# Reordering of the per-tile pipeline of the ViT layer on the tensor, scalar and vector engines, with the key transpose reassigned to another PSUM bank and long products split into parts

A Trainium2 kernel in raw Bass, reviewed for correctness before it was run.

## The reference

~~~python
import numpy as np
import jax
import jax.numpy as jnp
def _softmax(x, axis=-1):
    return jax.nn.softmax(x, axis=axis)
def _gelu(x):
    return jax.nn.gelu(x, approximate=True)
def _silu(x):
    return jax.nn.silu(x)
def _sigmoid(x):
    return jax.nn.sigmoid(x)
def _layernorm(x, axis=-1, eps=1e-05):
    m = jnp.mean(x, axis=axis, keepdims=True)
    v = jnp.var(x, axis=axis, keepdims=True)
    return (x - m) / jnp.sqrt(v + eps)
def _scatter_add(tgt, idx, src, axis=0):
    return tgt.at[idx].add(src)
def _segment_sum(src, seg, n):
    return jax.ops.segment_sum(src, seg, n)
kernel_name = 'mk_vit_tower_d1_tok_img4096_r4_4be77d'
def setup_inputs(seed: int=0):
    np.random.seed(seed)
    _w = jnp.asarray
    def _rec_inputs():
        import jax
        import jax.numpy as jnp
        _rk = jax.random.key(seed)
        x = -0.0043416 + 0.998921 * jax.random.normal(jax.random.fold_in(_rk, 1), (64, 64, 64, 2), jnp.float32)
        return x
    x = _rec_inputs()
    def _L0_tok_setup():
        import jax, jax.numpy as jnp
        import numpy as np
        H, N, CH = (64, 64, 1)
        key = jax.random.key(seed)
        k1, k2, k3 = jax.random.split(key, 3)
        A_abslog = jnp.log(jax.random.uniform(k1, (H, N), dtype=jnp.float32, minval=0.5, maxval=0.999))
        A_phase = jax.random.uniform(k2, (H, N), dtype=jnp.float32, minval=-np.pi, maxval=np.pi)
        C = jax.random.normal(k3, (CH, H, N, 2), dtype=jnp.float32)
        return {'A_abslog': A_abslog, 'A_phase': A_phase, 'C': C, 'L': 1024}
    _L0_tok_all = _L0_tok_setup()
    _L0_tok_in = {k: v for k, v in _L0_tok_all.items() if k in ('A_abslog', 'A_phase')}
    del _L0_tok_all
    def _L0_attn_setup():
        import math
        import jax, jax.numpy as jnp
        import numpy as np
        NUM_HEADS = 32
        HIDDEN = 1024
        HEAD_DIM = HIDDEN // NUM_HEADS
        NEG_INF = -1e+30
        def _alibi_slopes(n: int) -> jnp.ndarray:
            cp2 = 2 ** math.floor(math.log2(n))
            base = 2.0 ** (-2.0 ** (-(math.log2(cp2) - 3)))
            slopes = base ** np.arange(1, cp2 + 1, dtype=np.float64)
            if cp2 != n:
                extra_base = 2.0 ** (-2.0 ** (-(math.log2(2 * cp2) - 3)))
                rem = min(cp2, n - cp2)
                extra = extra_base ** np.arange(1, 1 + 2 * rem, 2, dtype=np.float64)
                slopes = np.concatenate([slopes, extra])
            return jnp.asarray(slopes, dtype=jnp.float32)
        key = jax.random.key(seed)
        k1, k2, k3 = jax.random.split(key, 3)
        B, S = (2, 512)
        hidden_states = jax.random.normal(k1, (B, S, HIDDEN), dtype=jnp.float32)
        Wqkv = jax.random.normal(k2, (HIDDEN, NUM_HEADS * HEAD_DIM + 2 * HEAD_DIM), dtype=jnp.float32) * 0.02
        Wo = jax.random.normal(k3, (HIDDEN, HIDDEN), dtype=jnp.float32) * 0.02
        return {'hidden_states': hidden_states, 'Wqkv': Wqkv, 'Wo': Wo}
    _L0_attn_all = _L0_attn_setup()
    _L0_attn_in = {k: v for k, v in _L0_attn_all.items() if k in ('Wqkv', 'Wo')}
    del _L0_attn_all
    def _L0_ffn_setup():
        import jax, jax.numpy as jnp
        import numpy as np
        IN_F = 1024
        OUT_F = 1024
        RANK = 8
        NUM_EXPERTS = 64
        TOP_K = 16
        ROUTER_DIM = 16
        ALPHA = 32
        SCALING = ALPHA / TOP_K
        BOTTLENECK = NUM_EXPERTS * RANK
        key = jax.random.key(seed)
        ks = jax.random.split(key, 5)
        x = jax.random.normal(ks[0], (4, 1024, IN_F), dtype=jnp.float32)
        bound_a = float(np.sqrt(6.0 / IN_F))
        A_w = jax.random.uniform(ks[1], (BOTTLENECK, IN_F), jnp.float32, -bound_a, bound_a)
        B_w = jax.random.normal(ks[2], (OUT_F, BOTTLENECK), dtype=jnp.float32) * 0.02
        Wq_w = jax.random.normal(ks[3], (ROUTER_DIM, IN_F), dtype=jnp.float32) * 0.02
        keys = jax.random.normal(ks[4], (NUM_EXPERTS, ROUTER_DIM), dtype=jnp.float32) * 0.01
        return {'x': x, 'A_w': A_w, 'B_w': B_w, 'Wq_w': Wq_w, 'keys': keys}
    _L0_ffn_all = _L0_ffn_setup()
    _L0_ffn_in = {k: v for k, v in _L0_ffn_all.items() if k in ('A_w', 'B_w', 'Wq_w', 'keys')}
    del _L0_ffn_all
    return {'x': x, 'L0_tok_A_abslog': _L0_tok_in['A_abslog'], 'L0_tok_A_phase': _L0_tok_in['A_phase'], 'L0_attn_Wqkv': _L0_attn_in['Wqkv'], 'L0_attn_Wo': _L0_attn_in['Wo'], 'L0_ffn_A_w': _L0_ffn_in['A_w'], 'L0_ffn_B_w': _L0_ffn_in['B_w'], 'L0_ffn_Wq_w': _L0_ffn_in['Wq_w'], 'L0_ffn_keys': _L0_ffn_in['keys']}
def reference(x, L0_tok_A_abslog, L0_tok_A_phase, L0_attn_Wqkv, L0_attn_Wo, L0_ffn_A_w, L0_ffn_B_w, L0_ffn_Wq_w, L0_ffn_keys):
    import jax
    import jax.numpy as jnp
    def _L0_tok_ref(A_abslog, A_phase, C, L):
        import jax, jax.numpy as jnp
        import numpy as np
        H, N, CH = (64, 64, 1)
        A = jnp.exp(A_abslog + 1j * A_phase)
        dtA = jnp.log(A)
        Cc = C[..., 0] + 1j * C[..., 1]
        Cc = Cc * (A - 1.0) / dtA
        t = jnp.arange(L, dtype=jnp.float32)
        K = jnp.exp(dtA[:, :, None] * t)
        K = jnp.einsum('chn,hnl->chl', Cc, K)
        return 2.0 * K.real
    def _L0_attn_ref(hidden_states, Wqkv, Wo):
        import math
        import jax, jax.numpy as jnp
        import numpy as np
        NUM_HEADS = 32
        HIDDEN = 1024
        HEAD_DIM = HIDDEN // NUM_HEADS
        NEG_INF = -1e+30
        def _alibi_slopes(n: int) -> jnp.ndarray:
            cp2 = 2 ** math.floor(math.log2(n))
            base = 2.0 ** (-2.0 ** (-(math.log2(cp2) - 3)))
            slopes = base ** np.arange(1, cp2 + 1, dtype=np.float64)
            if cp2 != n:
                extra_base = 2.0 ** (-2.0 ** (-(math.log2(2 * cp2) - 3)))
                rem = min(cp2, n - cp2)
                extra = extra_base ** np.arange(1, 1 + 2 * rem, 2, dtype=np.float64)
                slopes = np.concatenate([slopes, extra])
            return jnp.asarray(slopes, dtype=jnp.float32)
        B, S, H = hidden_states.shape
        nH, d = (NUM_HEADS, HEAD_DIM)
        scale = d ** (-0.5)
        qkv = hidden_states @ Wqkv
        q = qkv[..., :nH * d].reshape(B, S, nH, d)
        k = qkv[..., nH * d:nH * d + d]
        v = qkv[..., nH * d + d:]
        scores = jnp.einsum('bqhd,bkd->bhqk', q, k) * scale
        pos_q = jnp.arange(S)[:, None]
        pos_k = jnp.arange(S)[None, :]
        slopes = _alibi_slopes(nH)
        alibi = slopes[:, None, None] * (pos_k - pos_q).astype(jnp.float32)
        causal = pos_k <= pos_q
        scores = jnp.where(causal[None, None], scores + alibi[None], NEG_INF)
        probs = jax.nn.softmax(scores, axis=-1)
        attn = jnp.einsum('bhqk,bkd->bqhd', probs, v).reshape(B, S, H)
        return attn @ Wo
    def _L0_ffn_ref(x, A_w, B_w, Wq_w, keys):
        import jax, jax.numpy as jnp
        import numpy as np
        IN_F = 1024
        OUT_F = 1024
        RANK = 8
        NUM_EXPERTS = 64
        TOP_K = 16
        ROUTER_DIM = 16
        ALPHA = 32
        SCALING = ALPHA / TOP_K
        BOTTLENECK = NUM_EXPERTS * RANK
        q = jnp.einsum('bsd,rd->bsr', x, Wq_w)
        scores = jnp.einsum('bsr,er->bse', q, keys)
        top_vals, top_idx = jax.lax.top_k(scores, TOP_K)
        top_w = jax.nn.softmax(top_vals, axis=-1)
        gate = jnp.sum(jax.nn.one_hot(top_idx, NUM_EXPERTS, dtype=top_w.dtype) * top_w[..., None], axis=-2)
        z = jnp.einsum('bsd,nd->bsn', x, A_w)
        z = z.reshape(*z.shape[:-1], NUM_EXPERTS, RANK)
        z_gated = (z * gate[..., None]).reshape(*z.shape[:-2], BOTTLENECK)
        out = jnp.einsum('bsn,on->bso', z_gated, B_w) * SCALING
        return out
    h = _L0_tok_ref(L0_tok_A_abslog, L0_tok_A_phase, x, 1024)
    h = h + _L0_attn_ref(_layernorm(h, axis=-1), L0_attn_Wqkv, L0_attn_Wo)
    h = h + _L0_ffn_ref(_layernorm(h, axis=-1), L0_ffn_A_w, L0_ffn_B_w, L0_ffn_Wq_w, L0_ffn_keys)
    return h
_drawn_inputs = setup_inputs
def setup_inputs(seed=0):
    import zlib
    import numpy as np
    out = dict(_drawn_inputs(seed))
    spreads = {}
    factors = {}
    for name, (base, spread) in spreads.items():
        noise = np.random.default_rng([zlib.crc32(name.encode()), seed]).standard_normal(out[name].shape)
        drawn = base * np.exp(spread * noise) if base else spread * noise
        out[name] = jnp.asarray(drawn.astype(out[name].dtype))
    for name, factor in factors.items():
        out[name] = (out[name] * factor).astype(out[name].dtype)
    return out
~~~

## The kernel before

This version passed the check below.

Parts that the change does not touch are left out, as marked.

~~~python
import math
from contextlib import ExitStack
import numpy as np
import concourse.bass as bass
from concourse import mybir
F32 = mybir.dt.float32
F16 = mybir.dt.float16
I32 = mybir.dt.int32
ALU = mybir.AluOpType
ACT = mybir.ActivationFunctionType
AX = mybir.AxisListType.X
RMAX = bass.bass_isa.ReduceOp.max
P = 128
BATCH, SEQ, HID = 64, 64, 1024
MODES = 64
HEADS, DH = 32, 32
NE, RANK, TOPK, RDIM = 64, 8, 16, 16
BOT = NE * RANK
KT = HID // P
ZT = BOT // P
TILES = BATCH * SEQ // P
EPS = 1e-5
SOFT_SCALE = DH ** -0.5
FFN_SCALE = 32 / TOPK
HALF = 512
NQ, NA, NB = 4, 16, 16
TK = NA + NB + NQ
HC = 4
CHUNKS = SEQ // HC
MID = 4
ROUND = 12582912.0
TWO_PI_HI = 6.28125
TWO_PI_LO = 2 * math.pi - TWO_PI_HI
PI_SAFE = 3.1415925
TAKEN = -3.0e38
FIRST, LAST = -1, TILES + 1
STEADY = (3, TILES - 2)
def has(part, i):
    lo, hi = {"next": (-1, TILES - 2), "attn": (0, TILES - 1), "proj": (1, TILES), "ffn": (2, TILES + 1)}[part]
    return lo <= i <= hi
BANKS = {
    "turn": [("x2_0", "ffn"), ("x2_1", "ffn"), ("kT", "attn"), ("qT_0", "attn"), ("qT_1", "attn"),
             ("zT", "ffn"), ("x1_0", "next"), ("x1_1", "next")],
    "wide0": [("q_0", "attn"), ("z", "ffn"), ("f_1", "ffn"), ("o_1", "proj")],
    "wide1": [("q_1", "attn"), ("f_0", "ffn"), ("o_0", "proj")],
    "small": [("kv", "attn"), ("r", "ffn")],
    "sc0": [("s_0", "attn"), ("p_0", "attn"), ("a_0", "attn")],
    "sc1": [("s_1", "attn"), ("p_1", "attn"), ("a_1", "attn")],
    "sc2": [("s_2", "attn"), ("p_2", "attn")],
    "sc3": [("s_3", "attn"), ("p_3", "attn")],
}
BANK_OF = {user: bank for bank, users in BANKS.items() for user, _ in users}
def uses_before(user, i):
    users = BANKS[BANK_OF[user]]
    at = [u for u, _ in users].index(user)
    if not isinstance(i, int):
        return (i - STEADY[0]) * len(users) + uses_before(user, STEADY[0])
    return (sum(has(part, j) for j in range(FIRST, i) for _, part in users)
            + sum(has(part, i) for _, part in users[:at]))
def wait(eng, sem, value):
    if isinstance(value, int) and value <= 0:
        return
    eng.wait_ge(sem, value)
def steps(eng, body):
    for i in range(FIRST, STEADY[0]):
        body(i, lambda part, i=i: has(part, i))
    with eng.Fori(STEADY[0], STEADY[1]) as i:
        body(i, lambda part: True)
    for i in range(STEADY[1], LAST + 1):
        body(i, lambda part, i=i: has(part, i))
def vit_layer(nc, x, abslog, phase, wqkv, wo, aw, bw, wq, keys,
              ident_c, alibi_c, times_c, turns_c, out):
    ctx = ExitStack()
    with ctx:
        def sb(name, shape, dt=F32):
            return ctx.enter_context(nc.sbuf_tensor(name, shape, dt))
        def sem(name):
            return ctx.enter_context(nc.semaphore(name))
        h_dram = nc.dram_tensor("h_rows", [BATCH * SEQ, HID], F32, kind="Internal").ap()
        QKV = HID + 2 * DH
        wqkv_s = sb("wqkv_s", [P, 2, KT, QKV], F16)
        wa_s = sb("wa_s", [P, 2, KT, BOT], F16)
        wr_s = sb("wr_s", [P, 2, KT, NE], F16)
        wb_s = sb("wb_s", [P, 2, ZT, HID], F16)
        stage = sb("stage", [P, KT * QKV])
        ident = sb("ident", [P, P])
        scales = sb("scales", [P, 5, 8])
# ... lines 88 to 91 left out
        QW, OW, AW, BW, RW = range(5)
        ARENA = 25800
        arena = sb("arena", [P, ARENA])
        top = [0]
        def take(cols, dt=F32, rows=P):
            at = top[0]
            n = cols if dt == F32 else (cols + 1) // 2
# ... lines 99 to 110 left out
        RW_ = NA * NB
        DW_ = NQ * BATCH
# ... lines 113 to 149 left out
        ps = ctx.enter_context(nc.psum_tensor("ps", [P, 8, HALF], F32))
# ... lines 151 to 203 left out
        NPREP = 2 * KT + 1
        HI = [("x2_0", "ffn"), ("x2_1", "ffn"), ("zT", "ffn"), ("x1_0", "next"), ("x1_1", "next"),
              ("a_0", "attn"), ("a_1", "attn")]
        def hi_after(user, i):
# ... lines 208 to 210 left out
            return (sum(has(part, j) for j in range(FIRST, i) for _, part in HI)
                    + sum(has(part, i) for _, part in HI[:at + 1]))
        def filled(eng, user, i):
            wait(eng, full[BANK_OF[user]], uses_before(user, i) + 1)
        def emptied(eng, user, i):
            wait(eng, free[BANK_OF[user]], uses_before(user, i) + 1)
        def take_bank(eng, user, i):
            wait(eng, free[BANK_OF[user]], uses_before(user, i))
        def phase1_over(eng):
            eng.wait_ge(krow_ready, SEQ)
# ... lines 221 to 226 left out
        def _(sp):
            for dst, src in ((ident[:, :], ident_c), (al_s, abslog), (ph_s, phase)):
                sp.dma_start(dst, src).then_inc(const_in, 16)
            for dst, src in ((times, times_c), (turns, turns_c)):
                sp.dma_start(dst, src).then_inc(tab_in, 16)
            sp.dma_start(keys_s[0:NE, :], keys).then_inc(const_in, 16)
            sp.dma_start(wq_s[:, :], wq).then_inc(const_in, 16)
            x_v = x.rearrange("c h n t -> c (h n t)")
# ... lines 235 to 258 left out
            phase1_over(sp)
            sp.dma_start(alibi, alibi_c).then_inc(alibi_in, 16)
            def load(dst, tile, done):
                sp.dma_start(dst, h_dram[bass.ds(tile * P, P), :]).then_inc(done, 16)
            load(h_in, 0, h_loaded)
            def step(i, on):
# ... lines 265 to 282 left out
        def _(pe):
            eye = ident[:, :]
            pe.wait_ge(const_in, 16 * 5)
            for src, at in ((al_s, 0), (ph_s, 1)):
                for half in range(2):
                    mm = pe.matmul(ps[half * 64:half * 64 + 64, at, 0:SEQ], src, ident[0:SEQ, 0:SEQ],
                                   start=True, stop=True)
            mm.then_inc(poles_T, 1)
            pe.matmul(ps[0:RDIM, 2, 0:NE], keys_s[0:NE, :], ident[0:NE, 0:NE],
                      start=True, stop=True).then_inc(keys_T, 1)
            pe.wait_ge(tabs_ready, 1)
            def chunk_turn(n, j, b):
# ... lines 295 to 298 left out
                for t in range(2):
                    for h in range(HC):
                        for half in range(2):
                            mm = pe.matmul(ps[half * 64:half * 64 + 64, b, (t * HC + h) * 64:(t * HC + h + 1) * 64],
                                           v[:, h, t, :], ident[0:BATCH, 0:BATCH], start=True, stop=True)
                mm.then_inc(xT_ready, 1)
            def chunk_contract(n, b):
                wait(pe, r_ready, n + 1)
                wait(pe, d_ready, n + 1)
                for h in range(HC):
                    wait(pe, krow_ready, HC * (n - 1) + h + 1)
                    for q in range(2):
                        mm = pe.matmul(ps[:, 4 + h, q * RW_:(q + 1) * RW_],
                                       d_full[b][:, h * DW_ + q * P:h * DW_ + (q + 1) * P],
                                       r_full[b][:, h * RW_:(h + 1) * RW_], start=True, stop=True)
                    mm.then_inc(k_ready, 1)
            for b in range(2):
                chunk_turn(b, 0, b)
            chunk_contract(0, 0)
            chunk_turn(2, 1, 0)
            chunk_contract(1, 1)
            chunk_turn(3, 1, 1)
            with pe.Fori(1, CHUNKS // 2 - 1) as j:
                for b in range(2):
                    chunk_contract(2 * j + b, b)
                    chunk_turn(2 * j + b + 2, j + 1, b)
            for b in range(2):
                chunk_contract(CHUNKS - 2 + b, b)
            pe.wait_ge(krow_ready, SEQ)
            PASSES = ((0, 0), (0, 1), (1, 0))
            def product(dst, xt, w, ktiles, cols):
                n = 0
                for k in range(ktiles):
                    for s in (0, 1):
                        for ws in ((0, 1) if s == 0 else (0,)):
                            mm = pe.matmul(dst, xt[:, s, k, :], w[:, ws, k, cols],
                                           start=(n == 0), stop=(n == 3 * ktiles - 1))
                            n += 1
                return mm
            def fill(user, i, mm):
                mm.then_inc(full[BANK_OF[user]], 1)
            def turn(user, i, src, k0, nk):
                take_bank(pe, user, i)
                for k in range(nk):
                    mm = pe.transpose(bank["turn"][:, k * P:(k + 1) * P],
                                      src[:, (k0 + k) * P:(k0 + k + 1) * P], eye)
                fill(user, i, mm)
            def prepare_ffn_weights():
                n = 0
                pe.wait_ge(wscale, 4)
                take_bank(pe, "s_0", 2)
                for src, groups, per in ((0, KT, ZT), (ZT * HID, ZT, KT)):
                    for g in range(groups):
                        for part in range(per // 4):
                            wait(pe, prep_free, n)
                            for m in range(4):
                                mi = part * 4 + m
                                w = stage[:, src + mi * groups * P + g * P:src + mi * groups * P + (g + 1) * P]
                                mm = pe.transpose(bank["sc0"][:, m * P:(m + 1) * P], w, eye)
                            mm.then_inc(prep_full, 1)
                            n += 1
                pe.wait_ge(keys_Ts, 1)
                pe.wait_ge(prep_free, n)
                for k in range(KT):
                    mm = pe.matmul(bank["sc0"][:, k * NE:(k + 1) * NE], wq_s[:, k * P:(k + 1) * P], keysT_s[:, :],
                                   start=True, stop=True)
                mm.then_inc(prep_full, 1)
                pe.wait_ge(prep_free, NPREP)
            def step(i, on):
                if isinstance(i, int) and i == 0:
                    pe.wait_ge(w_lo, 1)
                    pe.wait_ge(blocks_zero, 1)
                if isinstance(i, int) and i == 2:
                    prepare_ffn_weights()
                if on("attn"):
                    emptied(pe, "x1_1", i - 1)
                    take_bank(pe, "kv", i)
                    fill("kv", i, product(bank["small"][:, 0:2 * DH], x1T, wqkv_s, KT, slice(HID, QKV)))
                if on("ffn"):
                    wait(pe, xn2_ready, i - 1)
                    turn("x2_0", i, xn2, 0, 4)
                if on("attn"):
                    take_bank(pe, "q_0", i)
                    fill("q_0", i, product(bank["wide0"], x1T, wqkv_s, KT, slice(0, HALF)))
                if on("ffn"):
                    turn("x2_1", i, xn2, 4, 4)
                if on("attn"):
                    take_bank(pe, "q_1", i)
                    fill("q_1", i, product(bank["wide1"], x1T, wqkv_s, KT, slice(HALF, HID)))
                    wait(pe, keys_copied, i + 1)
                    turn("kT", i, k_rep, 0, 1)
                    emptied(pe, "q_0", i)
                    turn("qT_0", i, q_row, 0, 4)
                if on("ffn"):
                    emptied(pe, "x2_1", i)
                    take_bank(pe, "z", i)
                    fill("z", i, product(bank["wide0"], x2T, wa_s, KT, slice(0, BOT)))
                if on("attn"):
                    emptied(pe, "q_1", i)
                    turn("qT_1", i, q_row, 4, 4)
                if on("ffn"):
                    take_bank(pe, "r", i)
                    fill("r", i, product(bank["small"][:, 0:NE], x2T, wr_s, KT, slice(0, NE)))
                if on("attn"):
                    for n in range(4):
                        take_bank(pe, f"s_{n}", i)
                        emptied(pe, f"qT_{n // 2}", i)
                        for g in range(2):
                            for b in range(2):
                                mm = pe.matmul(bank[f"sc{n}"][b * 64:(b + 1) * 64, g * 256:(g + 1) * 256],
                                               qT[:, 2 * n + g, b * 64:(b + 1) * 64],
                                               k_blk[:, b, :, :].rearrange("p j k -> p (j k)"),
                                               start=True, stop=True)
                        fill(f"s_{n}", i, mm)
                if on("ffn"):
                    emptied(pe, "z", i)
                    turn("zT", i, zg, 0, ZT)
                    emptied(pe, "zT", i)
                    take_bank(pe, "f_0", i)
                    fill("f_0", i, product(bank["wide1"], zT, wb_s, ZT, slice(0, HALF)))
                if on("next"):
                    wait(pe, xn1_ready, i + 2)
                    turn("x1_0", i, xn1, 0, 4)
                if on("ffn"):
                    take_bank(pe, "f_1", i)
                    fill("f_1", i, product(bank["wide0"], zT, wb_s, ZT, slice(HALF, HID)))
                if on("next"):
                    turn("x1_1", i, xn1, 4, 4)
                if on("proj"):
                    if isinstance(i, int) and i == 1:
                        pe.wait_ge(w_lo, 2)
                    emptied(pe, "a_1", i - 1)
                    take_bank(pe, "o_0", i)
                    fill("o_0", i, product(bank["wide1"], attT, wo_s, KT, slice(0, HALF)))
                    take_bank(pe, "o_1", i)
                    fill("o_1", i, product(bank["wide0"], attT, wo_s, KT, slice(HALF, HID)))
                if on("attn"):
                    for u in range(4):
                        wait(pe, probs_ready, 4 * i + u + 1)
                        take_bank(pe, f"p_{u}", i)
                        for m in range(4):
                            mm = pe.transpose(bank[f"sc{u}"][:, m * P:(m + 1) * P],
                                              probs[:, (4 * u + m) * P:(4 * u + m + 1) * P], eye)
                        fill(f"p_{u}", i, mm)
                    for u in range(4):
                        emptied(pe, f"p_{u}", i)
                        if u == 0:
                            emptied(pe, "kv", i)
                        for m in range(4):
                            pair = 4 * u + m
                            chunk = (pair // 2) % 4
                            for b in range(2):
                                mm = pe.matmul(bank[f"sc{u // 2}"][(pair % 2) * 64:(pair % 2) * 64 + 64,
                                                                   chunk * P + b * 64:chunk * P + (b + 1) * 64],
                                               v_blk[:, b, :], pT[:, pair, b * 64:(b + 1) * 64],
                                               start=True, stop=True)
                        if u % 2 == 1:
                            fill(f"a_{u // 2}", i, mm)
            steps(pe, step)
        @block.scalar
        def _(act):
            cp = ACT.Copy
            act.wait_ge(keys_T, 1)
            act.activation(keysT_s[:, :], ps[0:RDIM, 2, 0:NE], cp).then_inc(keys_Ts, 1)
            for v in range(2):
                act.wait_ge(arg_ready, v + 1)
# ... lines 465 to 467 left out
            def chunk(n, j, b):
                if not (isinstance(j, int) and j == 0):
                    act.wait_ge(k_stored[b], 64 * j)
                for h in range(HC):
                    wait(act, k_ready, HC * n + h + 1)
                    act.activation(krow[b][:, h * HALF:(h + 1) * HALF], ps[:, 4 + h, :], cp).then_inc(krow_ready, 1)
            def split_loaded(w, src, dst):
                act.wait_ge(wscale, w + 1)
                act.activation(src, src, cp, scale=scales[:, w, 4:5]).then_inc(w_scaled, 1)
                act.wait_ge(w_scaled, w + 1)
                act.activation(dst, src, cp).then_inc(w_hi, 1)
            for b in range(2):
                chunk(b, 0, b)
            with act.Fori(1, MID) as j:
                for b in range(2):
                    chunk(2 * j + b, j, b)
            split_loaded(QW, stage[:, :].rearrange("p (k n) -> p k n", k=KT), wqkv_s[:, 0, :, :])
            with act.Fori(MID, CHUNKS // 2) as j:
                for b in range(2):
                    chunk(2 * j + b, j, b)
            phase1_over(act)
            def prepare_ffn_weights():
                n = 0
                for w, groups, per, dst in ((AW, KT, ZT, wa_s), (BW, ZT, KT, wb_s)):
                    for g in range(groups):
                        for part in range(per // 4):
                            act.wait_ge(prep_full, n + 1)
                            act.activation(dst[:, 0, g, part * HALF:(part + 1) * HALF], bank["sc0"], cp,
                                           scale=scales[:, w, 4:5]).then_inc(prep_hi, 1)
                            n += 1
                act.wait_ge(wscale, 5)
                act.activation(wr_s[:, 0, :, :].rearrange("p k e -> p (k e)"), bank["sc0"], cp,
                               scale=scales[:, RW, 4:5]).then_inc(prep_hi, 1)
            def hi(user, i, dst):
                filled(act, user, i)
                act.activation(dst, bank[BANK_OF[user]], cp).then_inc(hi_done, 1)
            def evac(user, i, dst):
                filled(act, user, i)
                act.activation(dst, bank[BANK_OF[user]], cp).then_inc(free[BANK_OF[user]], 1)
            def halves(t, k0, nk):
                return t[:, 0, k0:k0 + nk, :].rearrange("p k t -> p (k t)")
            def step(i, on):
                if isinstance(i, int) and i == 2:
                    prepare_ffn_weights()
                if on("attn"):
                    filled(act, "kv", i)
                    act.activation(k_rep.rearrange("p (j d) -> p j d", j=4),
                                   bank["small"][:, 0:DH].unsqueeze(1).broadcast_to([P, 4, DH]),
                                   cp).then_inc(keys_copied, 1)
                    for b in range(2):
                        for m in range(2):
                            ins = act.activation(v_blk[m * 64:(m + 1) * 64, b, m * DH:(m + 1) * DH],
                                                 bank["small"][b * 64:(b + 1) * 64, DH:2 * DH], cp)
                    ins.then_inc(free["small"], 1)
                if on("ffn"):
                    hi("x2_0", i, halves(x2T, 0, 4))
                if on("attn"):
                    evac("q_0", i, q_row[:, 0:HALF])
                if on("ffn"):
                    hi("x2_1", i, halves(x2T, 4, 4))
                if on("attn"):
                    evac("q_1", i, q_row[:, HALF:HID])
                    filled(act, "kT", i)
                    for j in range(4):
                        rows = slice(j * 32, j * 32 + 32)
                        ins = act.activation(k_blk[rows, :, j, :],
                                             bank["turn"][rows, 0:P].rearrange("p (b k) -> p b k", b=2), cp)
                    ins.then_inc(free["turn"], 1)
                    evac("qT_0", i, qT[:, 0:4, :].rearrange("p g t -> p (g t)"))
                    evac("qT_1", i, qT[:, 4:8, :].rearrange("p g t -> p (g t)"))
                if on("ffn"):
                    wait(act, route, 8 * (i - 2) + 6)
                    act.activation(r_exp, r_exp, ACT.Exp).then_inc(route_exp, 1)
                    filled(act, "zT", i)
                    act.activation(halves(zT, 0, ZT), bank["turn"], cp).then_inc(hi_done, 1)
                if on("next"):
                    hi("x1_0", i, halves(x1T, 0, 4))
                    hi("x1_1", i, halves(x1T, 4, 4))
                if on("attn"):
                    for n in range(2):
                        wait(act, shifted, 2 * i + n + 1)
                        v = probs[:, n * 1024:(n + 1) * 1024]
                        act.activation(v, v, ACT.Exp).then_inc(exps_done, 1)
                    for u in range(4):
                        evac(f"p_{u}", i, pT[:, 4 * u:4 * u + 4, :].rearrange("p u t -> p (u t)"))
                    for u in range(2):
                        hi(f"a_{u}", i, halves(attT, 4 * u, 4))
                if isinstance(i, int) and i == 0:
                    split_loaded(OW, stage[:, 0:KT * HID].rearrange("p (k n) -> p k n", k=KT), wo_s[:, 0, :, :])
            steps(act, step)
        @block.gpsimd
        def _(pool):
            cnt = [0]
            def link(ins):
                cnt[0] += 1
                ins.then_inc(pool2, 1)
                pool.wait_ge(pool2, cnt[0])
            def scale_of_all(w):
                pool.wait_ge(wmax, w + 1)
                pool.partition_all_reduce(scales[:, w, 1:2], scales[:, w, 0:1], P, RMAX).then_inc(wmax_all, 1)
            def chunk(n, j, b):
                wait(pool, r_parts_ready, n + 1)
                wait(pool, k_ready, HC * (n - 1))
                pool.tensor_tensor(r_full[b], r_part[b][0], r_part[b][1], ALU.add).then_inc(r_ready, 1)
                wait(pool, d_parts_ready, n + 1)
                pool.tensor_tensor(d_full[b], d_part[b][0], d_part[b][1], ALU.add).then_inc(d_ready, 1)
            def lo_part(w, src, dst, hi_):
                pool.wait_ge(w_hi, w + 1)
                pool.tensor_tensor(dst, src, hi_, ALU.subtract).then_inc(w_lo, 1)
            for b in range(2):
                chunk(b, 0, b)
# ... lines 579 to 594 left out
            def rstd(l, n):
                done, v, base = rsd[l], rs[:, l, :], 6 * (n)
                wait(pool, mv_ready[l], n + 1)
                apart(pool)
                pool.tensor_scalar(v[:, 0:1], mv[:, l, 1:2], EPS, None, ALU.add).then_inc(done, 1)
                pool.wait_ge(done, base + 1)
                pool.tensor_tensor(v[:, 1:2], v[:, 0:1], half_neg, ALU.pow).then_inc(done, 1)
# ... lines 602 to 606 left out
                apart(pool)
                pool.tensor_scalar(v[:, 4:5], v[:, 3:4], -0.5, 1.5, ALU.mult, ALU.add).then_inc(done, 1)
                pool.wait_ge(done, base + 5)
                pool.tensor_tensor(v[:, 5:6], v[:, 1:2], v[:, 4:5], ALU.mult).then_inc(done, 1)
# ... lines 611 to 632 left out
        def _(dve):
            cnt = [0]
            def link(ins):
                cnt[0] += 1
                ins.then_inc(dve1, 1)
                dve.wait_ge(dve1, cnt[0])
            def wrap(dst, src, n_):
                link(dve.tensor_scalar(n_, src, 1 / (2 * math.pi), ROUND, ALU.mult, ALU.add))
                link(dve.tensor_scalar(n_, n_, ROUND, None, ALU.subtract))
# ... lines 642 to 687 left out
            def chunk(n, j, b):
                hs = bass.ds(n * HC, HC)
                wait(dve, r_ready, n - 1)
                for v in range(2):
                    alpha = vtab[v][:, hs, 0:NA].unsqueeze(3).broadcast_to([P, HC, NA, NB])
                    beta = vtab[v][:, hs, NA:NA + NB].unsqueeze(2).broadcast_to([P, HC, NA, NB])
                    ins = dve.tensor_tensor(r_part[b][v].rearrange("p (h a b) -> p h a b", h=HC, a=NA),
                                            alpha, beta, ALU.mult)
                ins.then_inc(r_parts_ready, 1)
                wait(dve, d_ready, n - 1)
                wait(dve, xT_ready, n + 1)
                for v in range(2):
                    xs = ps[:, b, v * HC * 64:(v + 1) * HC * 64].rearrange("p (h c) -> p h c", h=HC)
                    ins = dve.tensor_tensor(d_part[b][v].rearrange("p (h q c) -> p h q c", h=HC, q=NQ),
                                            xs.unsqueeze(2).broadcast_to([P, HC, NQ, BATCH]),
                                            gtab[v][:, hs, :].unsqueeze(3).broadcast_to([P, HC, NQ, BATCH]), ALU.mult)
                ins.then_inc(d_parts_ready, 1)
            def weight_max(w, view):
                dve.tensor_reduce(scales[:, w, 0:1], view, AX, ALU.max, apply_absolute_value=True).then_inc(wmax, 1)
            def weight_scale(w):
                dve.wait_ge(wmax_all, w + 1)
# ... lines 709 to 727 left out
            inv = [scales[:, w, 5:6] for w in range(5)]
            c_score, c_proj, c_ffn = (consts[:, k:k + 1] for k in range(3))
            link(dve.scalar_tensor_tensor(c_score, inv[QW], SOFT_SCALE, inv[QW], ALU.mult, ALU.mult))
            def prepare_ffn_weights():
                n = 0
                for w, groups, per, dst in ((AW, KT, ZT, wa_s), (BW, ZT, KT, wb_s)):
                    for g in range(groups):
                        for part in range(per // 4):
                            cols = slice(part * HALF, (part + 1) * HALF)
                            dve.wait_ge(prep_hi, n + 1)
                            dve.scalar_tensor_tensor(dst[:, 1, g, cols], bank["sc0"], scales[:, w, 4:5],
                                                     dst[:, 0, g, cols], ALU.mult, ALU.subtract).then_inc(prep_free, 1)
                            n += 1
                dve.wait_ge(prep_full, NPREP)
                weight_max(RW, bank["sc0"])
                weight_scale(RW)
                dve.wait_ge(prep_hi, NPREP)
                dve.scalar_tensor_tensor(wr_s[:, 1, :, :].rearrange("p k e -> p (k e)"), bank["sc0"], scales[:, RW, 4:5],
                                         wr_s[:, 0, :, :].rearrange("p k e -> p (k e)"),
                                         ALU.mult, ALU.subtract).then_inc(prep_free, 1)
            def lo(user, i, t, k0, nk):
                wait(dve, hi_done, hi_after(user, i))
                dve.tensor_tensor(t[:, 1, k0:k0 + nk, :].rearrange("p k t -> p (k t)"), bank[BANK_OF[user]],
                                  t[:, 0, k0:k0 + nk, :].rearrange("p k t -> p (k t)"),
                                  ALU.subtract).then_inc(free[BANK_OF[user]], 1)
            def norm_stats(l, src, n):
                for k in range(2):
                    dve.bn_stats(bn[:, l, 6 * k:6 * k + 6], src[:, k * HALF:(k + 1) * HALF]).then_inc(stats1, 1)
                wait(dve, stats1, 2 * (n + 1))
                apart(dve)
                dve.bn_aggr(mv[:, l, :], bn[:, l, :]).then_inc(mv_ready[l], 1)
            def normalise(l, src, dst, n, done):
                wait(dve, rsd[l], 6 * (n + 1))
                dve.tensor_scalar(dst, src, mv[:, l, 0:1], rs[:, l, 5:6], ALU.subtract, ALU.mult).then_inc(done, 1)
            def step(i, on):
                if isinstance(i, int) and i == 2:
                    prepare_ffn_weights()
                if on("ffn"):
                    lo("x2_0", i, x2T, 0, 4)
                    lo("x2_1", i, x2T, 4, 4)
                if on("next"):
                    wait(dve, h_loaded, 16 * (i + 2))
                    norm_stats(0, h_in, i + 1)
                if on("ffn"):
                    t = i - 2
                    filled(dve, "r", i)
                    base = 8 * t
                    dve.tensor_scalar(r_sc, bank["small"][:, 0:NE], inv[RW], None, ALU.mult).then_inc(free["small"], 1)
                    emptied(dve, "r", i)
                    apart(dve)
                    dve.max(m8a, r_sc).then_inc(route, 1)
                    wait(dve, route, base + 1)
                    apart(dve)
                    dve.match_replace(r_w1, m8a, r_sc, TAKEN).then_inc(route, 1)
                    wait(dve, route, base + 2)
                    apart(dve)
                    dve.max(m8b, r_w1).then_inc(route, 1)
                    wait(dve, route, base + 3)
                    apart(dve)
                    dve.match_replace(r_w2, m8b, r_w1, TAKEN).then_inc(route, 1)
                    wait(dve, route, base + 4)
                    dve.tensor_scalar(r_sel, r_w2, TAKEN, None, ALU.is_equal).then_inc(route, 1)
                    dve.tensor_scalar(r_exp, r_sc, m8a[:, 0:1], None, ALU.subtract).then_inc(route, 1)
                    wait(dve, route_exp, t + 1)
                    dve.scalar_tensor_tensor(r_gate, r_exp, 1.0, r_sel, ALU.mult, ALU.mult,
                                             accum_out=r_one[:, 0:1]).then_inc(route, 1)
                    wait(dve, route, base + 7)
                    dve.reciprocal(r_one[:, 1:2], r_one[:, 0:1]).then_inc(route, 1)
                    wait(dve, route, base + 8)
                    filled(dve, "z", i)
                    dve.scalar_tensor_tensor(zg.rearrange("p (e r) -> p e r", r=RANK),
                                             bank["wide0"].rearrange("p (e r) -> p e r", r=RANK), r_one[:, 1:2],
                                             r_gate.unsqueeze(2).broadcast_to([P, NE, RANK]),
                                             ALU.mult, ALU.mult).then_inc(free["wide0"], 1)
                if on("next"):
                    normalise(0, h_in, xn1, i + 1, xn1_ready)
                if on("attn"):
                    if isinstance(i, int) and i == 0:
                        dve.wait_ge(alibi_in, 16)
                    for n in range(4):
                        filled(dve, f"s_{n}", i)
                        cols = slice(n * HALF, (n + 1) * HALF)
                        dve.scalar_tensor_tensor(probs[:, cols], bank[f"sc{n}"], c_score, alibi[:, cols],
                                                 ALU.mult, ALU.add).then_inc(free[f"sc{n}"], 1)
                if on("ffn"):
                    lo("zT", i, zT, 0, ZT)
                p3 = probs.rearrange("p (h k) -> p h k", h=HEADS)
                if on("attn"):
                    emptied(dve, "s_3", i)
                    dve.tensor_reduce(smax, p3, AX, ALU.max).then_inc(max_ready, 1)
                if on("next"):
                    lo("x1_0", i, x1T, 0, 4)
                def result(n, user):
                    filled(dve, user, i)
                    cols = slice(n * HALF, (n + 1) * HALF)
                    dve.scalar_tensor_tensor(h_out[:, cols], bank[BANK_OF[user]], c_ffn, h_mid[:, cols],
                                             ALU.mult, ALU.add).then_inc(free[BANK_OF[user]], 1)
                if on("ffn"):
                    wait(dve, out_stored, 16 * (i - 2))
                    result(0, "f_0")
                if on("attn"):
                    wait(dve, max_ready, i + 1)
                    for n in range(2):
                        hh = slice(n * 16, (n + 1) * 16)
                        dve.tensor_tensor(p3[:, hh, :], p3[:, hh, :],
                                          smax[:, hh].unsqueeze(2).broadcast_to([P, 16, SEQ]),
                                          ALU.subtract).then_inc(shifted, 1)
                if on("next"):
                    lo("x1_1", i, x1T, 4, 4)
                if on("ffn"):
                    result(1, "f_1")
                if on("attn"):
                    wait(dve, exps_done, 2 * (i + 1))
                    dve.tensor_reduce(ssum, p3, AX, ALU.add).then_inc(sums, 1)
                    wait(dve, sums, 2 * i + 1)
                    dve.reciprocal(srec, ssum).then_inc(sums, 1)
                    wait(dve, sums, 2 * i + 2)
                    for n in range(4):
                        hh = slice(n * 8, (n + 1) * 8)
                        dve.tensor_tensor(p3[:, hh, :], p3[:, hh, :],
                                          srec[:, hh].unsqueeze(2).broadcast_to([P, 8, SEQ]),
                                          ALU.mult).then_inc(probs_ready, 1)
                if on("proj"):
                    wait(dve, hres_loaded, 16 * i)
                    for n, user in ((0, "o_0"), (1, "o_1")):
                        filled(dve, user, i)
                        cols = slice(n * HALF, (n + 1) * HALF)
                        dve.scalar_tensor_tensor(h_mid[:, cols], bank[BANK_OF[user]], c_proj, h_res[:, cols],
                                                 ALU.mult, ALU.add).then_inc(free[BANK_OF[user]], 1)
                        emptied(dve, user, i)
                        dve.bn_stats(bn[:, 1, 6 * n:6 * n + 6], h_mid[:, cols]).then_inc(stats2, 1)
                    wait(dve, stats2, 2 * i)
                    apart(dve)
# ... lines 861 to 901 left out
_INS = ["x", "L0_tok_A_abslog", "L0_tok_A_phase", "L0_attn_Wqkv", "L0_attn_Wo",
        "L0_ffn_A_w", "L0_ffn_B_w", "L0_ffn_Wq_w", "L0_ffn_keys"]
def kernel(**inputs):
# ... lines 905 to 908 left out
    for name, a in [(n, inputs[n]) for n in _INS] + list(_constants().items()):
        a = np.ascontiguousarray(a)
        arrays[f"in_{name}"] = a
        args.append(nc.dram_tensor(f"in_{name}", a.shape, mybir.dt.from_np(a.dtype), kind="ExternalInput").ap())
    out = nc.dram_tensor("out_rows", [BATCH * SEQ, HID], F32, kind="ExternalOutput").ap()
# ... lines 914 to 917 left out
~~~

## The change

The change aims to keep the tensor engine busy by filling waits with independent work. Long products (`q_1`, `z`, `f_0`, `f_1`) are cut with `product_part`, so transposes into the `turn` bank can run between their pieces. The key transpose `kT` moves to the `small` bank, which shortens the `turn` chain, and `r` is computed before `z` so that routing starts earlier. The scalar and vector engines are reordered to match, with layer-norm statistics and `xn1` produced earlier and the scores handled two at a time around `zT`.

~~~diff
--- before.py
+++ after.py
@@ -38,13 +38,13 @@
 def has(part, i):
     lo, hi = {"next": (-1, TILES - 2), "attn": (0, TILES - 1), "proj": (1, TILES), "ffn": (2, TILES + 1)}[part]
     return lo <= i <= hi
 BANKS = {
-    "turn": [("x2_0", "ffn"), ("x2_1", "ffn"), ("kT", "attn"), ("qT_0", "attn"), ("qT_1", "attn"),
+    "turn": [("x2_0", "ffn"), ("x2_1", "ffn"), ("qT_0", "attn"), ("qT_1", "attn"),
              ("zT", "ffn"), ("x1_0", "next"), ("x1_1", "next")],
     "wide0": [("q_0", "attn"), ("z", "ffn"), ("f_1", "ffn"), ("o_1", "proj")],
     "wide1": [("q_1", "attn"), ("f_0", "ffn"), ("o_0", "proj")],
-    "small": [("kv", "attn"), ("r", "ffn")],
+    "small": [("kv", "attn"), ("kT", "attn"), ("r", "ffn")],
     "sc0": [("s_0", "attn"), ("p_0", "attn"), ("a_0", "attn")],
     "sc1": [("s_1", "attn"), ("p_1", "attn"), ("a_1", "attn")],
     "sc2": [("s_2", "attn"), ("p_2", "attn")],
     "sc3": [("s_3", "attn"), ("p_3", "attn")],
@@ -326,22 +326,21 @@
                 chunk_contract(CHUNKS - 2 + b, b)
             pe.wait_ge(krow_ready, SEQ)
             PASSES = ((0, 0), (0, 1), (1, 0))
             def product(dst, xt, w, ktiles, cols):
-                n = 0
-                for k in range(ktiles):
-                    for s in (0, 1):
-                        for ws in ((0, 1) if s == 0 else (0,)):
-                            mm = pe.matmul(dst, xt[:, s, k, :], w[:, ws, k, cols],
-                                           start=(n == 0), stop=(n == 3 * ktiles - 1))
-                            n += 1
+                return product_part(dst, xt, w, ktiles, cols, 0, ktiles)
+            def product_part(dst, xt, w, ktiles, cols, k0, k1):
+                for k in range(k0, k1):
+                    for n, (s, ws) in enumerate(PASSES):
+                        mm = pe.matmul(dst, xt[:, s, k, :], w[:, ws, k, cols],
+                                       start=(k == 0 and n == 0), stop=(k == ktiles - 1 and n == 2))
                 return mm
             def fill(user, i, mm):
                 mm.then_inc(full[BANK_OF[user]], 1)
             def turn(user, i, src, k0, nk):
                 take_bank(pe, user, i)
                 for k in range(nk):
-                    mm = pe.transpose(bank["turn"][:, k * P:(k + 1) * P],
+                    mm = pe.transpose(bank[BANK_OF[user]][:, k * P:(k + 1) * P],
                                       src[:, (k0 + k) * P:(k0 + k + 1) * P], eye)
                 fill(user, i, mm)
             def prepare_ffn_weights():
                 n = 0
@@ -373,58 +372,75 @@
                 if on("attn"):
                     emptied(pe, "x1_1", i - 1)
                     take_bank(pe, "kv", i)
                     fill("kv", i, product(bank["small"][:, 0:2 * DH], x1T, wqkv_s, KT, slice(HID, QKV)))
+                if on("attn"):
+                    take_bank(pe, "q_0", i)
+                    fill("q_0", i, product(bank["wide0"], x1T, wqkv_s, KT, slice(0, HALF)))
+                    wait(pe, keys_copied, i + 1)
+                    turn("kT", i, k_rep, 0, 1)
                 if on("ffn"):
                     wait(pe, xn2_ready, i - 1)
                     turn("x2_0", i, xn2, 0, 4)
                 if on("attn"):
-                    take_bank(pe, "q_0", i)
-                    fill("q_0", i, product(bank["wide0"], x1T, wqkv_s, KT, slice(0, HALF)))
+                    take_bank(pe, "q_1", i)
+                    product_part(bank["wide1"], x1T, wqkv_s, KT, slice(HALF, HID), 0, 4)
                 if on("ffn"):
                     turn("x2_1", i, xn2, 4, 4)
                 if on("attn"):
-                    take_bank(pe, "q_1", i)
-                    fill("q_1", i, product(bank["wide1"], x1T, wqkv_s, KT, slice(HALF, HID)))
-                    wait(pe, keys_copied, i + 1)
-                    turn("kT", i, k_rep, 0, 1)
+                    fill("q_1", i, product_part(bank["wide1"], x1T, wqkv_s, KT, slice(HALF, HID), 4, KT))
+                if on("ffn"):
+                    emptied(pe, "x2_1", i)
+                    take_bank(pe, "r", i)
+                    fill("r", i, product(bank["small"][:, 0:NE], x2T, wr_s, KT, slice(0, NE)))
+                    take_bank(pe, "z", i)
+                    product_part(bank["wide0"], x2T, wa_s, KT, slice(0, BOT), 0, 3)
+                if on("attn"):
                     emptied(pe, "q_0", i)
                     turn("qT_0", i, q_row, 0, 4)
                 if on("ffn"):
-                    emptied(pe, "x2_1", i)
-                    take_bank(pe, "z", i)
-                    fill("z", i, product(bank["wide0"], x2T, wa_s, KT, slice(0, BOT)))
+                    product_part(bank["wide0"], x2T, wa_s, KT, slice(0, BOT), 3, 6)
                 if on("attn"):
                     emptied(pe, "q_1", i)
                     turn("qT_1", i, q_row, 4, 4)
                 if on("ffn"):
-                    take_bank(pe, "r", i)
-                    fill("r", i, product(bank["small"][:, 0:NE], x2T, wr_s, KT, slice(0, NE)))
-                if on("attn"):
-                    for n in range(4):
-                        take_bank(pe, f"s_{n}", i)
-                        emptied(pe, f"qT_{n // 2}", i)
-                        for g in range(2):
-                            for b in range(2):
-                                mm = pe.matmul(bank[f"sc{n}"][b * 64:(b + 1) * 64, g * 256:(g + 1) * 256],
-                                               qT[:, 2 * n + g, b * 64:(b + 1) * 64],
-                                               k_blk[:, b, :, :].rearrange("p j k -> p (j k)"),
-                                               start=True, stop=True)
-                        fill(f"s_{n}", i, mm)
+                    fill("z", i, product_part(bank["wide0"], x2T, wa_s, KT, slice(0, BOT), 6, KT))
+                def scores(n):
+                    take_bank(pe, f"s_{n}", i)
+                    emptied(pe, f"qT_{n // 2}", i)
+                    if n == 0:
+                        emptied(pe, "kT", i)
+                    for g in range(2):
+                        for b in range(2):
+                            mm = pe.matmul(bank[f"sc{n}"][b * 64:(b + 1) * 64, g * 256:(g + 1) * 256],
+                                           qT[:, 2 * n + g, b * 64:(b + 1) * 64],
+                                           k_blk[:, b, :, :].rearrange("p j k -> p (j k)"),
+                                           start=True, stop=True)
+                    fill(f"s_{n}", i, mm)
+                if on("attn"):
+                    scores(0)
+                    scores(1)
                 if on("ffn"):
                     emptied(pe, "z", i)
                     turn("zT", i, zg, 0, ZT)
+                if on("attn"):
+                    scores(2)
+                    scores(3)
+                if on("ffn"):
                     emptied(pe, "zT", i)
                     take_bank(pe, "f_0", i)
-                    fill("f_0", i, product(bank["wide1"], zT, wb_s, ZT, slice(0, HALF)))
+                    product_part(bank["wide1"], zT, wb_s, ZT, slice(0, HALF), 0, 2)
                 if on("next"):
                     wait(pe, xn1_ready, i + 2)
                     turn("x1_0", i, xn1, 0, 4)
                 if on("ffn"):
+                    fill("f_0", i, product_part(bank["wide1"], zT, wb_s, ZT, slice(0, HALF), 2, ZT))
                     take_bank(pe, "f_1", i)
-                    fill("f_1", i, product(bank["wide0"], zT, wb_s, ZT, slice(HALF, HID)))
+                    product_part(bank["wide0"], zT, wb_s, ZT, slice(HALF, HID), 0, 2)
                 if on("next"):
                     turn("x1_1", i, xn1, 4, 4)
+                if on("ffn"):
+                    fill("f_1", i, product_part(bank["wide0"], zT, wb_s, ZT, slice(HALF, HID), 2, ZT))
                 if on("proj"):
                     if isinstance(i, int) and i == 1:
                         pe.wait_ge(w_lo, 2)
                     emptied(pe, "a_1", i - 1)
@@ -518,27 +534,27 @@
                         for m in range(2):
                             ins = act.activation(v_blk[m * 64:(m + 1) * 64, b, m * DH:(m + 1) * DH],
                                                  bank["small"][b * 64:(b + 1) * 64, DH:2 * DH], cp)
                     ins.then_inc(free["small"], 1)
-                if on("ffn"):
-                    hi("x2_0", i, halves(x2T, 0, 4))
-                if on("attn"):
                     evac("q_0", i, q_row[:, 0:HALF])
-                if on("ffn"):
-                    hi("x2_1", i, halves(x2T, 4, 4))
-                if on("attn"):
-                    evac("q_1", i, q_row[:, HALF:HID])
                     filled(act, "kT", i)
                     for j in range(4):
                         rows = slice(j * 32, j * 32 + 32)
                         ins = act.activation(k_blk[rows, :, j, :],
-                                             bank["turn"][rows, 0:P].rearrange("p (b k) -> p b k", b=2), cp)
-                    ins.then_inc(free["turn"], 1)
+                                             bank["small"][rows, 0:P].rearrange("p (b k) -> p b k", b=2), cp)
+                    ins.then_inc(free["small"], 1)
+                if on("ffn"):
+                    hi("x2_0", i, halves(x2T, 0, 4))
+                    hi("x2_1", i, halves(x2T, 4, 4))
+                if on("attn"):
+                    evac("q_1", i, q_row[:, HALF:HID])
                     evac("qT_0", i, qT[:, 0:4, :].rearrange("p g t -> p (g t)"))
-                    evac("qT_1", i, qT[:, 4:8, :].rearrange("p g t -> p (g t)"))
                 if on("ffn"):
                     wait(act, route, 8 * (i - 2) + 6)
                     act.activation(r_exp, r_exp, ACT.Exp).then_inc(route_exp, 1)
+                if on("attn"):
+                    evac("qT_1", i, qT[:, 4:8, :].rearrange("p g t -> p (g t)"))
+                if on("ffn"):
                     filled(act, "zT", i)
                     act.activation(halves(zT, 0, ZT), bank["turn"], cp).then_inc(hi_done, 1)
                 if on("next"):
                     hi("x1_0", i, halves(x1T, 0, 4))
@@ -761,14 +777,16 @@
                 dve.tensor_scalar(dst, src, mv[:, l, 0:1], rs[:, l, 5:6], ALU.subtract, ALU.mult).then_inc(done, 1)
             def step(i, on):
                 if isinstance(i, int) and i == 2:
                     prepare_ffn_weights()
+                if on("next"):
+                    wait(dve, h_loaded, 16 * (i + 2))
+                    norm_stats(0, h_in, i + 1)
                 if on("ffn"):
                     lo("x2_0", i, x2T, 0, 4)
                     lo("x2_1", i, x2T, 4, 4)
                 if on("next"):
-                    wait(dve, h_loaded, 16 * (i + 2))
-                    norm_stats(0, h_in, i + 1)
+                    normalise(0, h_in, xn1, i + 1, xn1_ready)
                 if on("ffn"):
                     t = i - 2
                     filled(dve, "r", i)
                     base = 8 * t
@@ -798,20 +816,23 @@
                     dve.scalar_tensor_tensor(zg.rearrange("p (e r) -> p e r", r=RANK),
                                              bank["wide0"].rearrange("p (e r) -> p e r", r=RANK), r_one[:, 1:2],
                                              r_gate.unsqueeze(2).broadcast_to([P, NE, RANK]),
                                              ALU.mult, ALU.mult).then_inc(free["wide0"], 1)
-                if on("next"):
-                    normalise(0, h_in, xn1, i + 1, xn1_ready)
+                def biased(n):
+                    filled(dve, f"s_{n}", i)
+                    cols = slice(n * HALF, (n + 1) * HALF)
+                    dve.scalar_tensor_tensor(probs[:, cols], bank[f"sc{n}"], c_score, alibi[:, cols],
+                                             ALU.mult, ALU.add).then_inc(free[f"sc{n}"], 1)
                 if on("attn"):
                     if isinstance(i, int) and i == 0:
                         dve.wait_ge(alibi_in, 16)
-                    for n in range(4):
-                        filled(dve, f"s_{n}", i)
-                        cols = slice(n * HALF, (n + 1) * HALF)
-                        dve.scalar_tensor_tensor(probs[:, cols], bank[f"sc{n}"], c_score, alibi[:, cols],
-                                                 ALU.mult, ALU.add).then_inc(free[f"sc{n}"], 1)
+                    biased(0)
+                    biased(1)
                 if on("ffn"):
                     lo("zT", i, zT, 0, ZT)
+                if on("attn"):
+                    biased(2)
+                    biased(3)
                 p3 = probs.rearrange("p (h k) -> p h k", h=HEADS)
                 if on("attn"):
                     emptied(dve, "s_3", i)
                     dve.tensor_reduce(smax, p3, AX, ALU.max).then_inc(max_ready, 1)
~~~

## The check

The check is the build for the chip, then a run in the instruction-level simulator with its race detector on. The run must end, and the outputs must be finite and agree with the reference within bounds. The ways it can end:

A. it passes
B. a data race: two accesses to the same memory (SBUF, PSUM or DRAM) that nothing orders, a PSUM bank conflict among them
C. a semaphore race: a wait that different increments can meet, or an increment or clear that is not ordered with a wait and can change what the wait sees
D. deadlock or hang: instructions wait on each other for ever, whether the build finds the cycle, the simulator stops, or the run times out
E. NaN or inf turns up in an output or on the way
F. wrong values: finite, but they differ from the reference by more than the check allows
G. a read of memory that was never written or still holds another tile's data, or an access out of bounds
H. the build refuses the kernel: no space, an operand or instruction that the hardware rules do not allow, or a check of the builder such as low-precision accumulation
I. the chip stops the program with an error

## The review, before the run

**Bank order against the lists.** The full/free counts are right only if each bank is filled in the order of its `BANKS` list.
- The tensor engine now fills `turn` as x2_0, x2_1, qT_0, qT_1, zT, x1_0, x1_1. It fills `small` as kv, kT, r; `wide0` as q_0, z, f_1, o_1; and `wide1` as q_1, f_0, o_0. All four match.
- The steady formula uses `len(users)`, now 7 for `turn` and 3 for `small`. All parts are on from step 2 through step 30, so one step before `STEADY[0]` really is one full period. `emptied(pe, "x1_1", i - 1)` at i=3 is therefore correct.
- Edge steps filter by `has`. At i=32, `r` follows no kv or kT, and `uses_before` agrees.

**The `small` bank.** Scalar frees kv and kT; vector frees r.
- `turn("kT")` takes the bank only after the last `v_blk` copy has incremented `free["small"]`.
- `r` takes it after the last `k_blk` copy. The next kv takes it after the `r_sc` read.
- Each increment therefore follows the previous one causally, and no wait can be met by a stray increment. No engine reads the bank while the tensor engine writes it, which is the PSUM collision the Trainium skill's PSUM page warns about.
- The 128 fp32 columns fit one bank. `scores(0)` adds `emptied(pe, "kT", i)` before reading `k_blk`.

**Split accumulation groups.** `product_part` keeps the pass order (0,0), (0,1), (1,0). It sets `start` only at k=0, n=0 and `stop` only at the last k, n=2. Between the parts only `turn` is written. The PSUM page says a starting matmul clears bits only in its own bank, so the partial sums in `wide0` and `wide1` survive. The ranges 0–4–8, 0–3–6–8 and 0–2–4 cover every k once.

**Deadlock, one steady step.**
- Scalar runs kv, q_0, kT, x2_0, x2_1, q_1, qT_0, routing exp, qT_1, zT, x1.
- x2_1 needs vector's `lo("x2_0")`, which needs scalar's x2_0. That sits after kT, and kT has already been issued by the tensor engine.
- The exp needs route 6, which needs `r`. `r` is issued before qT_0, so qT_1 behind the exp cannot block it.
- `z` finishes after qT_1 is issued, and vector's `zg` waits for `z` and for the routing steps before it, the exp among them.
- Vector's `biased(0)` and `biased(1)` precede `lo("zT")`, and the tensor engine issues scores 0 and 1 before zT.
- Scores 2 and 3 need only qT_1 and the previous p banks. x1_0 needs zT freed, and x1_1 needs `lo("x1_0")`. No cycle.
- At i=-1, 0 and 1 there is no ffn, so vector's order is unchanged. At i=2 `prepare_ffn_weights` is still first on the tensor, scalar and vector engines.

**Early normalise.** `normalise(0, ...)` overwrites `xn1` sooner. Vector has already passed `lo("x1_1", i-1)`, whose `hi_done` wait follows the full count of that transpose, so the old reads are finished. `mv` is protected from gpsimd's read by the `rsd` wait of the previous step and from vector's own `normalise` by the `stats1` wait; `rs` is protected by gpsimd's `mv_ready` wait, whose increment follows that `normalise`. `h_in` is guarded by `h_loaded`.

**Other SBUF reuse.** Rewrites of `x1T`, `x2T`, `zT`, `qT`, `q_row`, `k_rep`, `k_blk` and `v_blk` all wait for a full count issued after the last reader in tensor program order. `zg` follows vector's own `lo("zT", i-1)`. `biased` waits for s_n(i), which follows the previous transposes of `probs`.

**hi_done.** Scalar still runs x2_0, x2_1, zT, x1_0, x1_1, a_0, a_1, the `HI` order.

**Numerics and shapes.** Operands, dtypes and accumulation order are unchanged. The four `k_blk` copies cover the same rows and columns as before.

**Least trusted place.** The sync and gpsimd step bodies are not shown. Vector now waits for `h_loaded` before freeing x2_0. That closes a cycle only if the load of `h_in` waits on this step's x2 drain, or if gpsimd waits on routing before `rstd(0)`. The visible `rstd` needs only `mv_ready`; what the load of the single `h_in` buffer waits for is not shown.

Chances: A 0.91, B 0.03, C 0.01, D 0.03, E 0.002, F 0.01, G 0.003, H 0.004, I 0.001.

Forecast: A.

## The result

The version passed the check.

## Which parts matter

Each of these was run through the same check:

- the change without its part at lines 534 to 765 (from `bank["turn"][rows, 0:P].rearrange("p (b k) -> p b k", b=2), cp)`) of the kernel before: deadlocked ("DeadlockException: Deadlock detected! / simulate(): machine quiescent with 43 timeline(s) still parked — deadlock: /   core 0 I-154: parked on SemWait { wait: SyncWait { sync_type: semaphore, id: 100, ant_name: Some("turn_full"), wait_mode: sem_ge_imm, wait_value: Some(2), wait_reg: None }, receive_overhead_ns: 0 }")

## Why

A central condition of the change is that the new fill order on the tensor engine still matches the drain order on scalar and vector, bank by bank.

**Counts.** `uses_before` turns the order of each `BANKS` list into semaphore values. The tensor engine fills `turn` as x2_0, x2_1, qT_0, qT_1, zT, x1_0, x1_1, and `small` as kv, kT, r. Both are the new list orders. In the steady loop these give 7 and 3 uses a trip, and all four parts are on from step 2 to step 30, so the loop from 3 to 29 repeats one exact period.

**The key transpose in `small`.** Three places moved together: the list entry, the destination `bank[BANK_OF[user]][:, k * P:(k + 1) * P]`, and scalar's read with `ins.then_inc(free["small"], 1)`. If scalar still incremented `free["turn"]`, at step 0 `free["small"]` would stop at 1, while `emptied(pe, "kT", i)` in `scores(0)` needs 2. That slip alone was not run.

**Order of kT and x2.** Scalar drains kT before x2_0, and the tensor engine issues kT before x2_0. Had the tensor engine kept kT after x2_1, its `take_bank` for x2_1 would wait for vector to free x2_0. Vector would wait for scalar's copy of x2_0, and scalar would stand earlier at `filled(act, "kT", i)`. That is a cycle (not run).

**Split products.** `start=(k == 0 and n == 0)` starts each group once, and only `turn` is written between the parts. By the Trainium skill's PSUM page, a starting matmul clears accumulation bits only in its own bank. A start at the first `k` of every part would have discarded the earlier partial sums (not run).

**Earlier `xn1`.** `normalise` now runs before routing. Vector has by then passed `lo("x1_1")` of the step before, whose `hi_done` wait follows the end of that transpose, so the old rows have been read.

**The run without a part.** Lines 534 to 765 end at the insertion of the early `norm_stats(0, h_in, i + 1)`. The removal of the later call lies below that range and stays. By these line numbers, that version has no call of `norm_stats(0, ...)` at all.

In code order at step -1:
- The only `mv_ready[0]` increment in the printed code is in `norm_stats`, and gpsimd's `rstd` waits for it.
- Vector waits in `normalise` on `wait(dve, rsd[l], 6 * (n + 1))` before it can increment `xn1_ready`.
- The tensor engine waits at `wait(pe, xn1_ready, i + 2)` before filling x1_0.
- Scalar waits for `turn_full` 1 for x1_0, and then 2 for x1_1.

The printed wait for 2 matches the full count of x1_1 at step -1; the message does not name the engine. The text shows one of 43 parked timelines. Scalar's stall at 1, and the stall on vector, are read from the code and not shown.

The same version also drops the drains of x2_0, x2_1 and q_1 and restores the `free["turn"]` increment. If the stall is at step -1, those losses were never reached. Read this way, the run shows that the two ends of a move belong together. It does not test the kT bank, the split products or the drain order separately. The step bodies of sync and most of gpsimd are left out, so for them only the pass speaks.

## On a chip

The change is about engine waiting, and nothing shown measures time, so whether it is faster on a chip is open. The Trainium skill's PSUM page says that two engines in one bank and quadrant at once raise an error. Here that rests on the semaphore waits in the code, those on `full`, `free` and `hi_done` among them, and no chip run is shown.

## The review in hindsight

The forecast of A was right. The deciding step was comparing the tensor engine's fill order with each `BANKS` list, and then walking scalar's drain order against it in one steady step.

The place it trusted least, vector's wait on `h_loaded` before freeing x2_0, held. As far as this check goes, the pass closes the doubt about the bodies left out. The review also gave the right reason for the split groups: `start` fires once, and only `turn` is written in between.

It checked the moved `norm_stats` for a cycle and for reuse of `mv` and `h_in`. It did not spell out that, in the printed code, this call alone feeds `mv_ready[0]` and so the first fill of `turn`. That is not an error, but it is the dependency behind the run without a part, as far as that run can be read.

## What to carry to other kernels

When work is reordered across engines that share banks by counted semaphores, write each bank's fill order and drain order side by side and compare both with the list that yields the counts. When a call is moved, check that it exists exactly once afterwards and name what its increment feeds: by the line numbers, the run without a part lost the statistics call, and it deadlocked. When an accumulation group is split, let only its first matmul start it and keep other writes out of its bank.
